# Earlier refill of the residual and attention buffers on the sync queue in the layer-1 preparation block

A Trainium2 kernel in raw Bass, reviewed for correctness before it was run.

## The reference

~~~python
import numpy as np
import jax
import jax.numpy as jnp
def _softmax(x, axis=-1):
    return jax.nn.softmax(x, axis=axis)
def _gelu(x):
    return jax.nn.gelu(x, approximate=True)
def _silu(x):
    return jax.nn.silu(x)
def _sigmoid(x):
    return jax.nn.sigmoid(x)
def _layernorm(x, axis=-1, eps=1e-5):
    m = jnp.mean(x, axis=axis, keepdims=True)
    v = jnp.var(x, axis=axis, keepdims=True)
    return (x - m) / jnp.sqrt(v + eps)
def _scatter_add(tgt, idx, src, axis=0):
    return tgt.at[idx].add(src)
def _segment_sum(src, seg, n):
    return jax.ops.segment_sum(src, seg, n)
kernel_name = 'mk_adj_preln_d2_adj_512_f775d3'
def setup_inputs(seed: int = 0):
    np.random.seed(seed)
    _w = jnp.asarray
    def _rec_inputs():
        import jax
        import jax.numpy as jnp
        _gk = jax.random.key(seed)
        x = -0.001003 + 1 * jax.random.normal(jax.random.fold_in(_gk, 1), (4096, 512), jnp.float32)
        _a = jax.random.bernoulli(jax.random.fold_in(_gk, 2), 0.0078125, (4096, 4096))
        _a = jnp.logical_or(_a, jnp.swapaxes(_a, -1, -2))
        _a = jnp.logical_or(_a, jnp.eye(4096, dtype=bool))
        adj = _a.astype(jnp.int32)
        return x, adj
    x, adj = _rec_inputs()
    def _L0_gnn_setup():
        import jax, jax.numpy as jnp
        import numpy as np
        N, IN_F, H, D = (3072, 512, 8, 64)
        key = jax.random.key(seed)
        k1, k2, k3, k4, k5 = jax.random.split(key, 5)
        x = jax.random.normal(k1, (N, IN_F), dtype=jnp.float32)
        adj = jax.random.randint(k2, (N, N), 0, 2, dtype=jnp.int32)
        s_W = (6.0 / (IN_F + H * D)) ** 0.5
        s_a = (6.0 / (H + D)) ** 0.5
        W = jax.random.uniform(k3, (H * D, IN_F), dtype=jnp.float32, minval=-s_W, maxval=s_W)
        a_src = jax.random.uniform(k4, (H, D), dtype=jnp.float32, minval=-s_a, maxval=s_a)
        a_dst = jax.random.uniform(k5, (H, D), dtype=jnp.float32, minval=-s_a, maxval=s_a)
        return {'x': x, 'adj': adj, 'W': W, 'a_src': a_src, 'a_dst': a_dst}
    _L0_gnn_all = _L0_gnn_setup()
    _L0_gnn_in = {k: v for k, v in _L0_gnn_all.items() if k in ('W', 'a_src', 'a_dst', )}
    del _L0_gnn_all
    def _L1_gnn_setup():
        import jax, jax.numpy as jnp
        import numpy as np
        N, D_IN, D_OUT = (8192, 512, 512)
        key = jax.random.key(seed)
        ks = jax.random.split(key, 8)
        scale_in = 1.0 / np.sqrt(D_IN)
        scale_cat = 1.0 / np.sqrt(2 * D_OUT)
        return {'x': jax.random.normal(ks[0], (N, D_IN), dtype=jnp.float32), 'adj': jax.random.randint(ks[1], (N, N), 0, 2, dtype=jnp.int32), 'W_self': jax.random.uniform(ks[2], (D_IN, D_OUT), jnp.float32, -scale_in, scale_in), 'b_self': jax.random.uniform(ks[3], (D_OUT,), jnp.float32, -scale_in, scale_in), 'W_nb': jax.random.uniform(ks[4], (D_IN, D_OUT), jnp.float32, -scale_in, scale_in), 'b_nb': jax.random.uniform(ks[5], (D_OUT,), jnp.float32, -scale_in, scale_in), 'W_comb': jax.random.uniform(ks[6], (2 * D_OUT, D_OUT), jnp.float32, -scale_cat, scale_cat), 'b_comb': jax.random.uniform(ks[7], (D_OUT,), jnp.float32, -scale_cat, scale_cat)}
    _L1_gnn_all = _L1_gnn_setup()
    _L1_gnn_in = {k: v for k, v in _L1_gnn_all.items() if k in ('W_self', 'b_self', 'W_nb', 'b_nb', 'W_comb', 'b_comb', )}
    del _L1_gnn_all
    return {
        "x": x,
        "adj": adj,
        "L0_gnn_W": _L0_gnn_in["W"],
        "L0_gnn_a_src": _L0_gnn_in["a_src"],
        "L0_gnn_a_dst": _L0_gnn_in["a_dst"],
        "L1_gnn_W_self": _L1_gnn_in["W_self"],
        "L1_gnn_b_self": _L1_gnn_in["b_self"],
        "L1_gnn_W_nb": _L1_gnn_in["W_nb"],
        "L1_gnn_b_nb": _L1_gnn_in["b_nb"],
        "L1_gnn_W_comb": _L1_gnn_in["W_comb"],
        "L1_gnn_b_comb": _L1_gnn_in["b_comb"],
    }
def reference(x, adj, L0_gnn_W, L0_gnn_a_src, L0_gnn_a_dst, L1_gnn_W_self, L1_gnn_b_self, L1_gnn_W_nb, L1_gnn_b_nb, L1_gnn_W_comb, L1_gnn_b_comb):
    import jax
    import jax.numpy as jnp
    def _L0_gnn_ref(x, adj, W, a_src, a_dst):
        import jax, jax.numpy as jnp
        import numpy as np
        N, IN_F, H, D = (3072, 512, 8, 64)
        n = x.shape[0]
        Hh, d = a_src.shape
        h = (x @ W.T).reshape(n, Hh, d)
        e_src = jnp.einsum('nhd,hd->nh', h, a_src)
        e_dst = jnp.einsum('nhd,hd->nh', h, a_dst)
        e = e_src[:, None, :] + e_dst[None, :, :]
        e = jax.nn.leaky_relu(e, negative_slope=0.2)
        mask = adj + jnp.eye(n, dtype=adj.dtype) > 0
        e = jnp.where(mask[:, :, None], e, -jnp.inf)
        alpha = jax.nn.softmax(e, axis=1)
        out = jnp.einsum('ijh,jhd->ihd', alpha, h)
        return out.reshape(n, Hh * d)
    def _L1_gnn_ref(x, adj, W_self, b_self, W_nb, b_nb, W_comb, b_comb):
        import jax, jax.numpy as jnp
        import numpy as np
        N, D_IN, D_OUT = (8192, 512, 512)
        mask = (adj > 0).astype(x.dtype)
        deg = jnp.sum(mask, axis=1, keepdims=True)
        agg = mask @ x / jnp.maximum(deg, 1.0)
        self_f = x @ W_self + b_self
        nb_f = agg @ W_nb + b_nb
        combined = jnp.concatenate([self_f, nb_f], axis=-1)
        out = combined @ W_comb + b_comb
        return jax.nn.relu(out)
    h = jnp.maximum(_layernorm(x, axis=-1), 0.0)
    x = x + _L0_gnn_ref(h, adj, L0_gnn_W, L0_gnn_a_src, L0_gnn_a_dst)
    h = jnp.maximum(_layernorm(x, axis=-1), 0.0)
    x = x + _L1_gnn_ref(h, adj, L1_gnn_W_self, L1_gnn_b_self, L1_gnn_W_nb, L1_gnn_b_nb, L1_gnn_W_comb, L1_gnn_b_comb)
    return x
_drawn_inputs = setup_inputs
def setup_inputs(seed=0):
    import zlib
    import numpy as np
    out = dict(_drawn_inputs(seed))
    spreads = {}
    factors = {'L0_gnn_a_src': 2.844, 'L1_gnn_b_self': 8.0, 'L1_gnn_b_nb': 8.0, 'L1_gnn_b_comb': 5.105}
    for name, (base, spread) in spreads.items():
        noise = np.random.default_rng([zlib.crc32(name.encode()), seed]).standard_normal(out[name].shape)
        drawn = base * np.exp(spread * noise) if base else spread * noise
        out[name] = jnp.asarray(drawn.astype(out[name].dtype))
    for name, factor in factors.items():
        out[name] = (out[name] * factor).astype(out[name].dtype)
    return out
~~~

## The kernel before

This version passed the check below.

Parts that the change does not touch are left out, as marked.

~~~python
import concourse.bass as bass
from concourse import mybir
from contextlib import ExitStack
F32 = mybir.dt.float32
BF16 = mybir.dt.bfloat16
FP16 = mybir.dt.float16
I32 = mybir.dt.int32
ALU = mybir.AluOpType
ACT = mybir.ActivationFunctionType
AX = mybir.AxisListType
RMAX = bass.bass_isa.ReduceOp.max
P = 128
F = 512
FC = F // P
H = 8
D = F // H
DE = D + 1
PP, PM = 3, 2
VP, VALW = PP * DE, (PP + PM) * DE
GSCALE = 2.0 ** 4
MSCALE = 2.0 ** 8
HSCALE = 2.0 ** 8
WSCALE = 2.0 ** 6
SLOPE = 0.2
EPS = 1e-5
BIG = float(2 ** 60)
IB = 1024
KB = IB // P
IB1 = 512
G = 2
LG = 4
RS, RM = 8, 4
BANKS = 8
def build(nc, x, adj, W, a_src, a_dst, W_self, b_self, W_nb, b_nb, W_comb, b_comb, out):
    N = x.shape[0]
    NT = N // P
    NB = N // IB
    NB1 = N // IB1
    NG = NT // G
    NL = NT // LG
    JQ = N // 4
    TQ = JQ // P
    TI = IB1 // P
    CB = TQ * TI * P // 1024
    def dram(name, shape, dt):
        return nc.dram_tensor(name, shape, dt, kind="Internal").ap()
    maskT = dram("maskT_dram", (N, N), BF16)
    diag_raw = dram("diag_dram", (P, NT, P), BF16)
    s_rows = dram("s_rows_dram", (NB, H, IB), F32)
    vals = dram("vals_dram", (H, P, NT, VALW), BF16)
    attn = dram("attn_dram", (NB, H, P, KB * D), F32)
    x1_self = dram("x1_self_dram", (NT, P, 2, F), F32)
    whole = ExitStack()
    with whole:
        def sem(name):
            return whole.enter_context(nc.semaphore(name))
        def sb(ctx, name, shape, dt):
            return ctx.enter_context(nc.sbuf_tensor(name, shape, dt))
        PS = whole.enter_context(nc.psum_tensor("PS", [P, BANKS, 512], F32))
# ... lines 60 to 68 left out
        c_i = sb(whole, "c_i", [P, H, NT], F32)
        bias_j = sb(whole, "bias_j", [P, NB, H, NT], F32)
        region = sb(whole, "region", [P, NT * F], F32)
        XH = region[:].rearrange("p (t f) -> p t f", t=NT)
# ... lines 73 to 81 left out
        with ExitStack() as ctx:
            Wl = sb(ctx, "Wl", [P, FC, F], F32)
            WT = sb(ctx, "WT", [P, FC, F], F32)
# ... lines 85 to 101 left out
            XP = 4
# ... lines 103 to 118 left out
            with nc.Block() as block:
# ... lines 120 to 150 left out
                def _(dve):
# ... lines 152 to 227 left out
                    with dve.Fori(0, NB1 - 1) as b:
                        quarters(b, False)
                    quarters(NB1 - 1, True)
                    dve.wait_ge(deg_done, 4 * NB1)
                    nc.vector.tensor_reduce(deg[:], degq[:], AX.X, ALU.add).then_inc(deg_done, 1)
# ... lines 233 to 313 left out
        with ExitStack() as ctx:
            bp = sb(ctx, "bp", [P, H, NT], F32)
            bm = sb(ctx, "bm", [P, H, NT], F32)
            dc = sb(ctx, "dc", [P, H, NT], F32)
# ... lines 318 to 339 left out
            B_W, B_BIAS = 2, 7
# ... lines 341 to 346 left out
            with nc.Block() as block:
                @block.sync
                def _(sp):
# ... lines 350 to 353 left out
                    sp.wait_ge(sT_ready, 1)
                    for b in range(NB):
                        sp.dma_start(s_rows[b].rearrange("h (k p) -> k h p", p=P), s_T[b * KB:(b + 1) * KB]).then_inc(s_out, 16)
                    for h in range(H - 1):
# ... lines 358 to 367 left out
                    sp.wait_ge(parts_out[1], 16 * (H // 2))
                    sp.wait_ge(s_out, 16 * NB)
                    sp.wait_ge(dg_out, 32)
                @block.gpsimd
# ... lines 372 to 387 left out
                def _(pe):
# ... lines 389 to 391 left out
                    for i in range(2):
# ... lines 393 to 402 left out
                        for c in range(FC):
                            nc.tensor.matmul(PS[:, B_BIAS, :], bwide[:, i * FC + c, :], Wc[:, c, :],
                                             start=i == 0 and c == 0, stop=i == 1 and c == FC - 1)
                        pe.wait_ge(fused_copied, 2 * i + 1)
                        for k in range(FC):
# ... lines 408 to 412 left out
                def _(dve):
# ... lines 414 to 418 left out
                    nc.vector.tensor_reduce(dmax[:], d_v, AX.X, ALU.max).then_inc(dmax_ready, 1)
                    for b in range(NB):
                        nc.vector.tensor_scalar(bias_j[:, b], d_v, BIG, None, ALU.mult)
                    dve.wait_ge(sT_ps, 1)
# ... lines 423 to 434 left out
                    def two_heads(hp, w):
                        def value(e, s):
                            b_ = (bp, bm)[s][:, bass.ds(hp * 2 + e, 1), :].rearrange("p o t -> p (o t)")
                            nc.vector.tensor_tensor(val[:, e, s, :, 0:D], XH[:, :, bass.ds((hp * 2 + e) * D, D)],
                                                    b_.unsqueeze(2).to_broadcast([P, NT, D]), ALU.mult)
# ... lines 440 to 472 left out
                def _(act):
# ... lines 474 to 476 left out
                    act.wait_ge(small, 1)
                    nc.scalar.activation(bp[:], dc[:], ACT.Exp).then_inc(exp_done, 1)
                    nc.scalar.activation(bm[:], dc[:], ACT.Exp, scale=SLOPE).then_inc(exp_done, 1)
                    act.wait_ge(small, 5)
# ... lines 481 to 505 left out
        m1_ld = [whole.enter_context(nc.semaphore(f"m1_ld{i}")) for i in range(2)]
        m1_dg = [whole.enter_context(nc.semaphore(f"m1_dg{i}")) for i in range(2)]
# ... lines 508 to 514 left out
        at_ld = [sem(f"at_ld{i}") for i in range(2)]
        def load_x(sp, b, e):
            sp.dma_start(x1[:, e], x[bass.ds(b * IB, IB), :].rearrange("(k p) f -> p k f", p=P)).then_inc(x_ld[e], 16)
        def load_attention(sp, b, e):
            sp.dma_start(at[:, e].rearrange("p h k d -> p h (k d)"),
                         attn[bass.ds(b, 1)].rearrange("o h p c -> (o p) h c")).then_inc(at_ld[e], 16)
        R = NB * H
        with ExitStack() as ctx:
# ... lines 523 to 538 left out
            ROUND = NG * KB
            JOIN = 7
            bias_f = bias_j[:].rearrange("p b h t -> p (b h t)")
            with nc.Block() as block:
                @block.sync
                def _(sp):
                    def load_srow(b, h):
                        r = b * H + h
                        sp.wait_ge(srow_ld, (r + 1) * 16)
                        sp.wait_ge(srow_used, r + 1)
                        sp.dma_start(srow[:, bass.ds(r % 2, 1)].rearrange("p o i -> p (o i)"),
                                     s_rows[bass.ds(b, 1), bass.ds(h, 1)].rearrange("o q i -> (o q) i").to_broadcast([P, IB])
                                     ).then_inc(srow_ld, 16)
                    def load_groups(b, h, with_mask):
                        r = b * H + h
                        for l in range(NL):
                            js = slice(l * LG, (l + 1) * LG)
                            sp.wait_ge(bank_done, r * ROUND + (l + 1) * (LG // G) * KB)
                            sp.wait_ge(vt_ld[l % 2], (r * (NL // 2) + l // 2 + 1) * 16)
                            sp.dma_start(vt[:, js, :], vals[bass.ds(h, 1), :, js, :].rearrange("o p t c -> (o p) t c")
                                         ).then_inc(vt_ld[l % 2], 16)
                            if with_mask:
                                sp.wait_ge(mt_ld[l % 2], (b * (NL // 2) + l // 2 + 1) * 16)
                                sp.dma_start(mt[:, js, :], maskT[l * LG * P:(l + 1) * LG * P, bass.ds(b * IB, IB)]
                                             .rearrange("(t p) i -> p t i", p=P)).then_inc(mt_ld[l % 2], 16)
                    for ld in (srow_ld, *vt_ld, *mt_ld):
                        sp.sem_inc(ld, 16)
                    with sp.Fori(0, NB) as b:
                        load_srow(b, 0)
                        load_groups(b, 0, True)
                        sp.wait_ge(parts_out[1], 16 + 16 * (H // 2))
                        with sp.Fori(1, H) as h:
                            load_srow(b, h)
                            load_groups(b, h, False)
                    sp.wait_ge(mm_ready, R * NG)
                    load_x(sp, 0, 0)
                    load_attention(sp, 0, 0)
                @block.scalar
                def _(act):
                    act.sem_inc(srow_used, 2)
                    act.sem_inc(acc_ready, KB)
                    def steps(r, c):
                        for u in range(RS):
                            act.wait_ge(mp_ready, r * NG + c * RS + u + 1)
                            for j in range(G):
                                last = nc.scalar.activation(stp[:, u, j, :], srow[:, bass.ds(r % 2, 1)].rearrange("p o i -> p (o i)"),
                                                            ACT.Relu, bias=bias_f[:, bass.ds(r * NT + c * (RS * G) + u * G + j, 1)])
                            last.then_inc(step_ready, 1)
                    def copy_out(r):
                        act.wait_ge(acc_free, r + 1)
                        for k in range(KB):
                            act.wait_ge(bank_done, (r + 2) * ROUND - KB + k + 1)
                            nc.scalar.activation(acc[:, k].rearrange("p q c -> p (q c)"), PS[:, k, 0:VALW],
                                                 ACT.Copy).then_inc(acc_ready, 1)
                    def store(r):
                        act.wait_ge(join, (r + 1) * JOIN)
                        act.dma_start(attn.rearrange("b h p c -> (b h) p c")[bass.ds(r, 1)].rearrange("o p c -> (o p) c"),
                                      o_sb[:].rearrange("p k c -> p (k c)")).then_inc(o_out, 16)
                    act.sem_inc(o_out, 16)
                    act.wait_ge(srow_ld, 32)
                    steps(0, 0)
                    act.dma_start(vals[H - 1], parts[:, 1]).then_inc(parts_out[1], 16)
                    with act.Fori(1, NG // RS) as c:
                        steps(0, c)
                    act.wait_ge(parts_out[1], 16 + 16 * (H // 2))
                    with act.Fori(1, R) as r:
                        act.wait_ge(srow_ld, (r + 2) * 16)
                        steps(r, 0)
                        act.wait_ge(step_ready, r * NG)
                        act.sem_inc(srow_used, 1)
                        copy_out(r - 1)
                        with act.Fori(1, NG // RS) as c:
                            steps(r, c)
                        store(r - 1)
                    copy_out(R - 1)
                    store(R - 1)
                    act.wait_ge(o_out, (R + 1) * 16)
                @block.vector
                def _(dve):
                    dve.sem_inc(mp_ready, RS)
                    with dve.Fori(0, NB) as b:
                        with dve.Fori(0, H) as h:
                            with dve.Fori(0, NG // RS) as c:
                                def group(u):
                                    return (b * H + h) * NG + c * RS + u, mt[:, bass.ds(c * (RS * G) + u * G, G), :]
                                def plus(u):
                                    n, m_ = group(u)
                                    l = u * G // LG
                                    dve.wait_ge(step_ready, n + 1)
                                    dve.wait_ge(mt_ld[l % 2], (b * (NL // 2) + c * (RS * G // LG // 2) + l // 2 + 2) * 16)
                                    dve.wait_ge(bank_done, ROUND - (RM - 1) * KB + n * KB)
                                    nc.vector.tensor_tensor(mp[:, u % RM], stp[:, u], m_, ALU.min).then_inc(mp_ready, 1)
                                def minus(u):
                                    n, m_ = group(u)
                                    dve.wait_ge(mp_ready, n + RS + 1)
                                    nc.vector.tensor_tensor(mm[:, u % RM], m_, mp[:, u % RM], ALU.subtract).then_inc(mm_ready, 1)
                                for u in range(0, RS, 2):
                                    plus(u)
                                    plus(u + 1)
                                    minus(u)
                                    minus(u + 1)
                @block.tensor
                def _(pe):
                    pe.sem_inc(bank_done, ROUND)
                    def group(r, c, u, opens):
                        l = u * G // LG
                        pe.wait_ge(vt_ld[l % 2], (r * (NL // 2) + c * (RM * G // LG // 2) + l // 2 + 2) * 16)
                        pe.wait_ge(mm_ready, r * NG + c * RM + u + 1)
                        for k in range(KB):
                            if opens:
                                pe.wait_ge(acc_ready, r * KB + k + 1)
                            for j in range(G):
                                v = vt[:, bass.ds(c * (RM * G) + u * G + j, 1), :].rearrange("p o c -> p (o c)")
                                first = opens and j == 0
                                nc.tensor.matmul(PS[:, k, 0:VP], mp[:, u, j, k * P:(k + 1) * P], v[:, 0:VP],
                                                 start=first, stop=not first, skip_group_check=True)
                                last = nc.tensor.matmul(PS[:, k, VP:VALW], mm[:, u, j, k * P:(k + 1) * P], v[:, VP:VALW].bitcast(FP16),
                                                        start=False, stop=True, skip_group_check=True)
                            last.then_inc(bank_done, 1)
                    with pe.Fori(0, R) as r:
                        for u in range(RM):
                            group(r, 0, u, u == 0)
                        with pe.Fori(1, NG // RM) as c:
                            for u in range(RM):
                                group(r, c, u, False)
                @block.gpsimd
                def _(pool):
                    nc.gpsimd.memset(minus1[:], -1.0).then_inc(set_up, 1)
                    pool.wait_ge(set_up, 1)
                    pool.sem_inc(acc_free, 1)
                    with pool.Fori(0, NB) as b:
                        with pool.Fori(0, H) as h:
                            r = b * H + h
                            def step(n, ins, *also):
                                ins.then_inc(join, 1)
                                pool.wait_ge(join, r * JOIN + n)
                            def rows_of(c):
                                return c[:, bass.ds(h, 1), bass.ds(b * KB, KB)].rearrange("p o k -> p (o k)").unsqueeze(2) \
                                    .to_broadcast([P, KB, DE])
                            pool.wait_ge(acc_ready, (r + 2) * KB)
                            step(1, nc.gpsimd.tensor_tensor(whole_s[:], acc[:, :, 0:PP + 1:PP, :], acc[:, :, 1:PP + 2:PP, :], ALU.add))
                            step(2, nc.gpsimd.tensor_tensor(whole_s[:, :, 0, :], whole_s[:, :, 0, :], acc[:, :, 2, :], ALU.add))
                            pool.sem_inc(acc_free, 1)
                            step(3, nc.gpsimd.tensor_tensor(whole_s[:, :, 0, :], whole_s[:, :, 0, :], rows_of(a_i), ALU.mult))
                            step(4, nc.gpsimd.tensor_tensor(whole_s[:, :, 1, :], whole_s[:, :, 1, :], rows_of(c_i), ALU.mult))
                            step(5, nc.gpsimd.tensor_tensor(joined[:], whole_s[:, :, 0, :], whole_s[:, :, 1, :], ALU.add))
                            step(6, nc.gpsimd.tensor_tensor(rden[:], joined[:, :, D], minus1[:], ALU.pow))
                            pool.wait_ge(o_out, (r + 1) * 16)
                            step(7, nc.gpsimd.tensor_tensor(o_sb[:], joined[:, :, 0:D], rden[:].unsqueeze(2).to_broadcast([P, KB, D]),
                                                            ALU.mult))
        layer1 = ExitStack()
        gh = sb(layer1, "gh", [P, NT, F], FP16)
        gl = sb(layer1, "gl", [P, NT, F], FP16)
        m1a = sb(layer1, "m1a", [P, NT, IB1], BF16)
        with ExitStack() as ctx:
            UNSCALE = 1.0 / (HSCALE * WSCALE)
            h1 = sb(ctx, "h1", [P, 2, F], F32)
            h1_parts = sb(ctx, "h1_parts", [P, 2, 2, F], FP16)
            h1T = sb(ctx, "h1T", [P, 2, 2 * FC, P], FP16)
            sf = sb(ctx, "sf", [P, 2, F], F32)
            stats1 = sb(ctx, "stats1", [P, KB, 6], F32)
            mv1 = sb(ctx, "mv1", [P, KB, 2], F32)
            ve1, sd1, tmp1 = (sb(ctx, n, [P, KB], F32) for n in ("ve1", "sd1", "tmp1"))
            gate = sb(ctx, "gate", [P, 1], F32)
            rstd1 = sb(ctx, "rstd1", [P, 2, KB], F32)
            nmr1 = sb(ctx, "nmr1", [P, 2, KB], F32)
            x1_ready, st1, sd1_ready, ln_ready, h1_ready, h1_lo_ready, hT_ps, hT_ready, both_ps, self_ready, gh_ready, gl_ready = (
                sem(n) for n in ("x1_ready", "st1", "sd1_ready", "ln_ready", "h1_ready", "h1_lo_ready", "hT_ps", "hT_ready",
                                 "both_ps", "self_ready", "gh_ready", "gl_ready"))
            x1_out = [sem(f"x1_out{i}") for i in range(2)]
            sf_out = [sem(f"sf_out{i}") for i in range(2)]
            LN = 7
            PAIR = 2 * KB
            NPAIR = NB // 2
            with nc.Block() as block:
                @block.sync
                def _(sp):
                    def store(b, bp, e):
                        sp.wait_ge(x1_ready, (b + 1) * KB)
                        sp.dma_start(x1_self[bass.ds(b * KB, KB), :, 0, :].rearrange("k p f -> p k f"), x1[:, e]).then_inc(x1_out[e], 16)
                        for k in range(KB):
                            sp.wait_ge(self_ready, 2 + b * KB + k + 1)
                            sp.dma_start(x1_self[bass.ds(b * KB + k, 1), :, 1, :].rearrange("o p f -> (o p) f"),
                                         sf[:, k % 2]).then_inc(sf_out[k % 2], 16)
                        sp.wait_ge(x1_out[e], (bp + 2) * 16)
                    for e in range(2):
                        sp.sem_inc(x1_out[e], 16)
                        sp.sem_inc(sf_out[e], 16)
                    load_x(sp, 1, 1)
                    load_attention(sp, 1, 1)
                    load_mask(sp, m1a, 0, 0, 1)
                    with sp.Fori(0, NPAIR - 1) as bp:
                        for e in range(2):
                            store(bp * 2 + e, bp, e)
                            load_x(sp, bp * 2 + e + 2, e)
                            load_attention(sp, bp * 2 + e + 2, e)
                    for e in range(2):
                        store(NB - 2 + e, NPAIR - 1, e)
                    for e in range(2):
                        sp.wait_ge(sf_out[e], 16 * NT // 2 + 16)
                @block.vector
                def _(dve):
                    def residual(b, bp, e, k):
                        if k == 0:
                            dve.wait_ge(x_ld[e], (bp + 1) * 16)
                            dve.wait_ge(at_ld[e], (bp + 1) * 16)
                        nc.vector.tensor_tensor(x1[:, e, k].rearrange("p (h d) -> p h d", d=D),
                                                x1[:, e, k].rearrange("p (h d) -> p h d", d=D),
                                                at[:, e, :, k, :], ALU.add).then_inc(x1_ready, 1)
                        dve.wait_ge(x1_ready, b * KB + k + 1)
                        nc.vector.bn_stats(stats1[:, k], x1[:, e, k]).then_inc(st1, 1)
                    def coefficients(b, e, k0=0, k1=KB):
                        ks = slice(k0, k1)
                        call = b + 1 if (k0, k1) == (0, KB) else k0 // (KB // 2)
                        dve.wait_ge(st1, b * 2 * KB + k0 + k1)
                        nc.vector.memset(gate[:], 0.0)
                        for k in range(k0, k1):
                            nc.vector.bn_aggr(mv1[:, k], stats1[:, k]).then_inc(st1, 1)
                        dve.wait_ge(st1, b * 2 * KB + 2 * k1)
                        def ln(n, ins):
                            ins.then_inc(ln_ready, 1)
                            dve.wait_ge(ln_ready, call * LN + n)
                        ln(1, nc.vector.tensor_scalar(ve1[:, ks], mv1[:, ks, 1], EPS, None, ALU.add))
                        dve.wait_ge(sd1_ready, call + 1)
                        rs = rstd1[:, e, ks]
                        ln(2, nc.vector.reciprocal(rs, sd1[:, ks]))
                        ln(3, nc.vector.tensor_tensor(tmp1[:, ks], rs, rs, ALU.mult))
                        ln(4, nc.vector.tensor_tensor(tmp1[:, ks], tmp1[:, ks], ve1[:, ks], ALU.mult))
                        ln(5, nc.vector.tensor_scalar(tmp1[:, ks], tmp1[:, ks], -0.5 * HSCALE, 1.5 * HSCALE, ALU.mult, ALU.add))
                        ln(6, nc.vector.tensor_tensor(rs, rs, tmp1[:, ks], ALU.mult))
                        ln(7, nc.vector.scalar_tensor_tensor(out=nmr1[:, e, ks], in0=mv1[:, ks, 0], scalar=-1.0, in1=rs,
                                                             op0=ALU.mult, op1=ALU.mult))
                    def products_out(b, k):
                        t = b * KB + k
                        dve.wait_ge(both_ps, t + 3)
                        dve.wait_ge(sf_out[k % 2], (b * (KB // 2) + k // 2 + 1) * 16)
                        nc.vector.scalar_tensor_tensor(out=sf[:, k % 2], in0=PS[:, 2 + k % 2, :], scalar=UNSCALE, in1=bias_row,
                                                       op0=ALU.mult, op1=ALU.add).then_inc(self_ready, 1)
                        dve.wait_ge(gh_ready, t + 1)
                        nc.vector.scalar_tensor_tensor(out=gl[:, bass.ds(t, 1)].rearrange("p o f -> p (o f)"), in0=PS[:, 4 + k % 2, :],
                                                       scalar=GSCALE * UNSCALE, in1=gh[:, bass.ds(t, 1)].rearrange("p o f -> p (o f)"),
                                                       op0=ALU.mult, op1=ALU.subtract).then_inc(gl_ready, 1)
                    def h1_rest(t, k):
                        dve.wait_ge(h1_ready, t + 1)
                        dve.wait_ge(hT_ps, t + 1)
                        nc.vector.tensor_tensor(h1_parts[:, k % 2, 1], h1[:, k % 2], h1_parts[:, k % 2, 0],
                                                ALU.subtract).then_inc(h1_lo_ready, 1)
                    def tiles(b, bp, e, ahead):
                        for k in range(KB):
                            if ahead and k < KB // 2:
                                residual(b + 1, bp + e, 1 - e, 2 * k)
                                residual(b + 1, bp + e, 1 - e, 2 * k + 1)
                            if ahead and k == KB // 2:
                                coefficients(b + 1, 1 - e)
                            if ahead or k < KB - 2:
                                h1_rest(b * KB + k + 2, k)
                            products_out(b, k)
                    dve.sem_inc(self_ready, 2)
                    dve.sem_inc(gl_ready, 2)
                    for k0 in (0, KB // 2):
                        for k in range(k0, k0 + KB // 2):
                            residual(0, 0, 0, k)
                        coefficients(0, 0, k0, k0 + KB // 2)
                        if k0 == 0:
                            h1_rest(0, 0)
                            h1_rest(1, 1)
                    with dve.Fori(0, NPAIR - 1) as bp:
                        tiles(bp * 2, bp, 0, True)
                        tiles(bp * 2 + 1, bp, 1, True)
                    tiles(NB - 2, NPAIR - 1, 0, True)
                    tiles(NB - 1, NPAIR - 1, 1, False)
                @block.scalar
                def _(act):
                    def root(call, ks=slice(0, KB)):
                        act.wait_ge(ln_ready, call * LN + 1)
                        nc.scalar.activation(sd1[:, ks], ve1[:, ks], ACT.Sqrt).then_inc(sd1_ready, 1)
                        act.wait_ge(ln_ready, (call + 1) * LN)
                    def normalise(t, p):
                        e, k = p // KB, p % KB
                        act.wait_ge(hT_ps, t + 1)
                        for h1_ in (h1[:, k % 2], h1_parts[:, k % 2, 0]):
                            last = nc.scalar.activation(h1_, x1[:, e, k], ACT.Relu, bias=nmr1[:, e, k:k + 1],
                                                        scale=rstd1[:, e, k:k + 1])
                        last.then_inc(h1_ready, 1)
                    def transposed(t, p):
                        act.wait_ge(hT_ps, t + 3)
                        act.wait_ge(both_ps, t + 1)
                        nc.scalar.activation(h1T[:, p % 2], bank16(p % 2, FP16).rearrange("p (k c) -> p k c", k=2 * FC), ACT.Copy).then_inc(hT_ready, 1)
                    def high(t, p):
                        act.wait_ge(both_ps, t + 3)
                        nc.scalar.activation(gh[:, bass.ds(t, 1)].rearrange("p o f -> p (o f)"), PS[:, 4 + p % 2, :], ACT.Copy,
                                             scale=GSCALE * UNSCALE).then_inc(gh_ready, 1)
                    def tiles(bp, last):
                        t0 = bp * PAIR
                        for p in range(PAIR):
                            if p == KB // 2 + 1:
                                root(bp * 2 + 2)
                            if p == KB + KB // 2 + 1 and not last:
                                root(bp * 2 + 3)
                            if p > 0:
                                high(t0 + p - 1, p - 1)
                            if p < PAIR - 1 or not last:
                                transposed(t0 + p + 1, p + 1)
                            if p < PAIR - 2 or not last:
                                normalise(t0 + p + 2, (p + 2) % PAIR)
                        high(t0 + PAIR - 1, PAIR - 1)
                    root(0, slice(0, KB // 2))
                    act.sem_inc(hT_ready, 2)
                    normalise(0, 0)
                    normalise(1, 1)
                    transposed(0, 0)
                    root(1, slice(KB // 2, KB))
                    with act.Fori(0, NPAIR - 1) as bp:
                        tiles(bp, False)
                    tiles(NPAIR - 1, True)
                @block.tensor
                def _(pe):
                    def transposes(t, k):
                        pe.wait_ge(h1_lo_ready, t + 1)
                        pe.wait_ge(hT_ready, t + 1)
                        for c in range(2 * FC):
                            last = nc.tensor.transpose(bank16(k % 2, FP16)[:, c * P:(c + 1) * P],
                                                       h1_parts[:, k % 2, c // FC, c % FC * P:(c % FC + 1) * P], identh[:])
                        last.then_inc(hT_ps, 1)
                    def products(t, k):
                        pe.wait_ge(hT_ready, t + 3)
                        pe.wait_ge(self_ready, t + 1)
                        pe.wait_ge(gl_ready, t + 1)
                        for i, bank in enumerate((2, 4)):
                            for c in range(FC):
                                for hp, wp in ((0, 0), (0, 1), (1, 0)):
                                    last = nc.tensor.matmul(PS[:, bank + k % 2, :], h1T[:, k % 2, hp * FC + c, :],
                                                            w_parts[:, i * FC + c, wp, :],
                                                            start=c == 0 and hp == wp, stop=c == FC - 1 and hp == 1)
                        last.then_inc(both_ps, 1)
                    pe.sem_inc(hT_ps, 2)
                    pe.sem_inc(both_ps, 2)
                    transposes(0, 0)
                    with pe.Fori(0, NB - 1) as b:
                        for k in range(KB):
                            transposes(b * KB + k + 1, k + 1)
                            products(b * KB + k, k)
                    for k in range(KB):
                        t = (NB - 1) * KB + k
                        if k < KB - 1:
                            transposes(t + 1, k + 1)
                        products(t, k)
        with ExitStack() as ctx:
            xs = sb(ctx, "xs", [P, 4, 2, F], F32)
            fin = sb(ctx, "fin", [P, 2, F], F32)
            xs_ld = [sem(f"xs_ld{i}") for i in range(TI)]
            fin_out = [sem(f"fin_out{i}") for i in range(2)]
            sum_ps, y_ready, fin_ready = (sem(n) for n in ("sum_ps", "y_ready", "fin_ready"))
            JL = 4
            with nc.Block() as block:
                @block.sync
                def _(sp):
                    load_mask(sp, m1b, 1, 1, 1)
                    with sp.Fori(0, NB1 // 2 - 1) as bp:
                        for e, m1_ in enumerate((m1a, m1b)):
                            sp.wait_ge(sum_ps, (bp * 2 + e + 1) * TI)
                            load_mask(sp, m1_, e, bp * 2 + 2 + e, bp + 2)
                @block.gpsimd
                def _(pool):
                    with pool.Fori(0, NB1) as b:
                        for ti in range(TI):
                            pool.wait_ge(fin_ready, b * TI + ti + 1)
                            pool.dma_start(xs[:, ti].rearrange("p s f -> p (s f)"),
                                           x1_self[bass.ds(b * TI + ti, 1)].rearrange("o p s f -> (o p) (s f)")).then_inc(xs_ld[ti], 16)
                @block.tensor
                def _(pe):
                    with pe.Fori(0, NB1 // 2) as bp:
                        for e, m1_ in enumerate((m1a, m1b)):
                            pe.wait_ge(m1_dg[e], (bp + 1) * 16 * TI)
                            for ti in range(TI):
                                pe.wait_ge(y_ready, (bp * 2 + e) * TI + ti + 1)
                                def tiles(j0, first, last_):
                                    for j in range(JL):
                                        for g_ in (gh, gl):
                                            ins = nc.tensor.matmul(
                                                PS[:, ti, :], m1_[:, bass.ds(j0 + j, 1), ti * P:(ti + 1) * P].rearrange("p o c -> p (o c)"),
                                                g_[:, bass.ds(j0 + j, 1), :].rearrange("p o c -> p (o c)"),
                                                start=first and j == 0 and g_ is gh, stop=last_ and j == JL - 1 and g_ is gl)
                                    return ins
                                tiles(0, True, False)
                                with pe.Fori(JL, NT - JL, JL) as j0:
                                    tiles(j0, False, False)
                                tiles(NT - JL, False, True).then_inc(sum_ps, 1)
                @block.vector
                def _(dve):
# ... lines 929 to 953 left out
_INS = ["x", "adj", "L0_gnn_W", "L0_gnn_a_src", "L0_gnn_a_dst", "L1_gnn_W_self", "L1_gnn_b_self",
        "L1_gnn_W_nb", "L1_gnn_b_nb", "L1_gnn_W_comb", "L1_gnn_b_comb"]
def kernel(**inputs):
# ... lines 957 to 959 left out
    from concourse.bass_utils import run_bass_kernel_spmd as _run
    nc = _bacc.Bacc("TRN2", target_bir_lowering=False, num_devices=1)
    arrays, args = {}, []
    for name in _INS:
        a = _np.ascontiguousarray(inputs[name])
        arrays[f"in_{name}_dram"] = a
        args.append(nc.dram_tensor(f"in_{name}_dram", a.shape, _mybir.dt.from_np(a.dtype), kind="ExternalInput").ap())
    out = nc.dram_tensor("out_0_dram", inputs["x"].shape, _mybir.dt.float32, kind="ExternalOutput").ap()
# ... lines 968 to 971 left out
~~~

## The change

The sync engine's `store` should refill the two-slot `x1` and `at` buffers earlier, so the vector engine does not wait for inputs when it starts the next row block. The attention slot is reloaded as soon as every residual add of its block is done. The `x` slot is reloaded before the last two `sf` stores, once the scalar engine has normalised the block's last tile and the `x1` write-out has landed. The last pair loads nothing, so its wait for the `x1` stores moves to the end of the sync program.

~~~diff
--- before.py
+++ after.py
@@ -712,30 +712,34 @@
             NPAIR = NB // 2
             with nc.Block() as block:
                 @block.sync
                 def _(sp):
-                    def store(b, bp, e):
+                    def store(b, bp, e, more):
                         sp.wait_ge(x1_ready, (b + 1) * KB)
                         sp.dma_start(x1_self[bass.ds(b * KB, KB), :, 0, :].rearrange("k p f -> p k f"), x1[:, e]).then_inc(x1_out[e], 16)
+                        if more:
+                            load_attention(sp, b + 2, e)
                         for k in range(KB):
+                            if more and k == KB - 2:
+                                sp.wait_ge(h1_ready, (b + 1) * KB)
+                                sp.wait_ge(x1_out[e], (bp + 2) * 16)
+                                load_x(sp, b + 2, e)
                             sp.wait_ge(self_ready, 2 + b * KB + k + 1)
                             sp.dma_start(x1_self[bass.ds(b * KB + k, 1), :, 1, :].rearrange("o p f -> (o p) f"),
                                          sf[:, k % 2]).then_inc(sf_out[k % 2], 16)
-                        sp.wait_ge(x1_out[e], (bp + 2) * 16)
                     for e in range(2):
                         sp.sem_inc(x1_out[e], 16)
                         sp.sem_inc(sf_out[e], 16)
                     load_x(sp, 1, 1)
                     load_attention(sp, 1, 1)
                     load_mask(sp, m1a, 0, 0, 1)
                     with sp.Fori(0, NPAIR - 1) as bp:
                         for e in range(2):
-                            store(bp * 2 + e, bp, e)
-                            load_x(sp, bp * 2 + e + 2, e)
-                            load_attention(sp, bp * 2 + e + 2, e)
+                            store(bp * 2 + e, bp, e, True)
                     for e in range(2):
-                        store(NB - 2 + e, NPAIR - 1, e)
+                        store(NB - 2 + e, NPAIR - 1, e, False)
                     for e in range(2):
+                        sp.wait_ge(x1_out[e], 16 * NPAIR + 16)
                         sp.wait_ge(sf_out[e], 16 * NT // 2 + 16)
                 @block.vector
                 def _(dve):
                     def residual(b, bp, e, k):
~~~

## The check

The check is the build for the chip, then a run in the instruction-level simulator with its race detector on. The run must end, and the outputs must be finite and agree with the reference within bounds. The ways it can end:

A. it passes
B. a data race: two accesses to the same memory (SBUF, PSUM or DRAM) that nothing orders, a PSUM bank conflict among them
C. a semaphore race: a wait that different increments can meet, or an increment or clear that is not ordered with a wait and can change what the wait sees
D. deadlock or hang: instructions wait on each other for ever, whether the build finds the cycle, the simulator stops, or the run times out
E. NaN or inf turns up in an output or on the way
F. wrong values: finite, but they differ from the reference by more than the check allows
G. a read of memory that was never written or still holds another tile's data, or an access out of bounds
H. the build refuses the kernel: no space, an operand or instruction that the hardware rules do not allow, or a check of the builder such as low-precision accumulation
I. the chip stops the program with an error

## The review, before the run

Sizes: N = 4096, so NT = 32, KB = 8, NB = 4 and NPAIR = 2. The sync `Fori(0, NPAIR - 1)` makes one trip, handling b = 0 and 1 with `more` true. Blocks 2 and 3 follow with `more` false.

**`x1[:, e]` overwritten by the early `load_x` (the place deserving the least trust).** Four kinds of access must finish before the DMA writes the slot.
- The in-place residual add is covered by `sp.wait_ge(x1_ready, (b + 1) * KB)`.
- The store to `x1_self` is covered by `sp.wait_ge(x1_out[e], (bp + 2) * 16)`. `x1_out[e]` starts at 16 and gains 16 per trip, so 32 at bp = 0 means this store has landed.
- The two Relu reads in `normalise` are covered by `sp.wait_ge(h1_ready, (b + 1) * KB)`. `h1_ready` has no initial increment and rises once per tile in tile order, so 8 means tiles 0 to 7 and 16 means tiles 8 to 15. The increment sits on the second activation. `h1_rest` already relies on it to cover the first.
- `bn_stats` runs after the `x1_ready` increment, so that wait does not cover the last one. `coefficients` waits on `st1` before raising `ln_ready`, and `root` makes the scalar engine wait for `(call + 1) * LN` before normalising those tiles. `h1_ready` therefore carries this order to sync.

**`at[:, e]` overwritten by the early `load_attention`.** Its only reader is the `tensor_tensor` in `residual`, and that instruction raises `x1_ready`. At `(b + 1) * KB` all eight reads of the slot are complete. The `attn` DRAM was finished in the previous block, which ends on `act.wait_ge(o_out, (R + 1) * 16)`.

**Deadlock.** Sync now waits on `h1_ready` before it stores `sf` tile 6 of the block.
- It gets there only after `self_ready` reached `2 + b * KB + 6`, meaning `products_out(b, 5)` ran.
- On the vector engine `h1_rest(b * KB + 7, 5)` precedes that call and itself waits for `h1_ready` of `(b + 1) * KB`. The new wait is already met on arrival.
- The `x1_out` wait depends only on a DMA already issued.
- Vector work on tiles 6 and 7 needs the `sf` stores of tiles 4 and 5, both issued before k = 6.
- `tiles(1, ...)` needs block 2 in slot 0, issued in `store(0)`. `tiles(2, ...)` needs block 3 in slot 1, issued in `store(1)`. Neither load waits for work that needs it.

**Semaphore counts.**
- `x_ld[e]` and `at_ld[e]` each get two loads, so they reach 32. Vector waits are 16 and then 32. The second load is issued only after the first was consumed, through `x1_ready`, so two loads never share a count in flight.
- `x1_out[e]` ends at 16 + 2 * 16 = 48, and `16 * NPAIR + 16` is 48. The two slots have separate semaphores, and the first store on each was waited for inside the loop.
- `sf_out[e]` ends at 16 + 16 * 16 = 272, which equals `16 * NT // 2 + 16`.

**End of block.** Dropping the wait inside the last two stores is safe. Nothing reloads those slots in this block, and both `x1_out` waits precede its end. The later gpsimd reads of `x1_self`, and any reuse of this memory, come after that.

**Indices and build.** `b + 2` with `b = bp * 2 + e` gives the same blocks 2 and 3 as the removed calls. The access patterns and DMA shapes are unchanged. `h1_ready` is in scope, and the wait expression has the same form as the one on `x1_ready`.

**Numerics and PSUM.** No arithmetic changes. Every PSUM bank keeps its `hT_ps`, `both_ps`, `self_ready`, `gh_ready` and `gl_ready` guards, which hold whatever the timing.

Chances: A 94%, B 2%, C 1%, D 1%, E 0.3%, F 0.7%, G 0.3%, H 0.5%, I 0.2%.

Forecast: A

## The result

The version passed the check.

## Which parts matter

Each of these was run through the same check:

- the change without its part at lines 723 to 723 (from `sp.wait_ge(x1_out[e], (bp + 2) * 16)`) of the kernel before: passed the check

## Why

The change moves two refills earlier, so what matters is whether every access to the old contents finishes first, and whether the new waits can stall the engines. The full change passed.

**The `at` slot.** Its only reader is the add in `residual`, which raises `x1_ready`. `sp.wait_ge(x1_ready, (b + 1) * KB)` therefore covers all eight reads before `load_attention(sp, b + 2, e)`. Issuing that load ahead of this wait would let it overwrite unread heads (not run).

**The `x1` slot, engine reads.** `normalise` reads each tile twice, and only the second activation raises `h1_ready`. A count of `(b + 1) * KB` means the block's last tile is normalised. `bn_stats` is ordered through `st1`, then `ln_ready`, then the wait in `root`.

By code order there is a second guard. Before k = 6, sync has seen `self_ready` at 2 + 8b + 6, which means `products_out(b, 5)` ran. Ahead of that call, `h1_rest(b * KB + 7, 5)` waited for the same `h1_ready` count. So at k = KB - 2 the explicit wait is already met. At an earlier k it would carry the order alone: before k = 4, `self_ready` implies only `h1_rest` of local tile 5.

**The `x1` slot, the outgoing DMA.** `sp.wait_ge(x1_out[e], (bp + 2) * 16)` puts the store's read before the load's write. At bp = 0 it asks for 32, which is 16 from the initial increment plus 16 from this store. Asking for `(bp + 1) * 16` would be met by the initial increment and would not itself wait for this store (not run).

**Where the load sits.** With the `h1_ready` wait at k = 0, code order gives this chain:
- Sync, the holder of the `sf` stores, would stand before storing local tile 0.
- The vector engine would stand in `products_out(b, 2)`, waiting on `sf_out[0]` for that store.
- It could not reach `h1_rest` of tile 5, so PE could not run `transposes` of tile 5.
- The scalar engine would wait in `transposed` of tile 5, before normalising tiles 6 and 7, so `h1_ready` would never reach the count.

That would be a deadlock (not run). At k = KB - 2 stores 0 to 5 have been issued, and tiles 6 and 7 need no store after those of 4 and 5.

**Final counts.** With NPAIR = 2, `x1_out[e]` ends at 16 + 2 * 16 = 48, equal to `16 * NPAIR + 16`. A larger target would never be met.

**What the runs decide.** Keeping the old `x1_out` wait at the end of `store` also passed. It is thus harmless to the check, and the full run shows that it is not needed once the final wait stands. No run drops the `h1_ready` wait, the `x1_out` wait before `load_x`, or the final one. How far each is needed rests on the code alone. Nothing shown says how much time the change saves.

## On a chip

The skill's DMA page says data has landed only after the full increment of 16 and that two DMAs through one queue are not ordered; the `x1_out` wait before `load_x` asks for the full count before the slot is refilled. The simulator pass leaves open the real DMA and engine timing on a chip, and whether the earlier refills shorten the run; nothing shown measures either.

## The review in hindsight

The forecast was right. The deciding step was to list every access to `x1[:, e]`, including `bn_stats`, which runs after the increment of `x1_ready`, and to name the semaphore that orders each before the new load.

The deadlock step was equally important: it placed `h1_rest(b * KB + 7, 5)` before `products_out(b, 5)` and concluded that "The new wait is already met on arrival." It stopped one step short, since the same chain makes `self_ready` a second guard for the engine reads.

"The later gpsimd reads of `x1_self`, and any reuse of this memory, come after that" quotes no line; it relies on the block's end separating the two blocks, as the version before did. This did not affect the outcome.

## What to carry to other kernels

When a buffer refill is moved earlier, list every access to the old contents, outgoing DMAs and statistics reads included, and find the wait that orders each one before the new write. For a DMA still reading the buffer, wait for its full completion count: count the initial increments into the target, and check that no other DMA in flight on the same semaphore can fill that count, unless the wait asks for the total of them all. Then check that the engine taking the new wait is not holding back stores that the awaited work needs. A wait moved to the end of a program should have its total recounted over all trips.
